# A change to a kernel

A Trainium2 kernel in Tile for eight cores. Each change is traced through the code before it is run; then its result is given, and at the end why.

## The kernel

This version passes the check below. Lines that stand in the diff are not repeated here, as marked.

~~~python
import concourse.bass as bass
import concourse.tile as tile
from concourse import mybir
BF = mybir.dt.bfloat16
F32 = mybir.dt.float32
ACTF = mybir.ActivationFunctionType
ALU = mybir.AluOpType
AX = mybir.AxisListType
NB = 2
S = 512
T = 4
D = 256
# ... lines 13 to 19 stand in the diff
    pass
def setup(tc, k, ins):
# ... lines 22 to 33 stand in the diff
        out=k.ident[:], in_=k.ident[:], compare_op=ALU.not_equal, fill=1.0,
        base=0, pattern=[[-1, 128]], channel_multiplier=1,
# ... lines 36 to 97 stand in the diff
    w1n = k.ov.tile([128, 18, D], BF, name="w1n", offset=38912)
    nc.sync.dma_start(out=w1n[:, 0:16, :], in_=ins["L0_ffn_W1"].rearrange("e i h -> i e h"))
# ... lines 100 to 111 stand in the diff
    wgn = k.stage.tile([16, D], BF, name="wgn")
    nc.sync.dma_start(out=wgn[:], in_=ins["L0_ffn_Wg"])
    ecb = c.tile([128, E], BF, name="ecb")
    nc.sync.dma_start(out=ecb[:], in_=ins["L0_ffn_bias_corr"].partition_broadcast(128))
    k.ecb = c.tile([128, E], F32, name="ecbf")
    nc.vector.tensor_copy(out=k.ecb[:], in_=ecb[:])
    k.wg = c.tile([128, 2, E], BF, name="wgT")
    ps = k.mm.tile([128, 1024], BF, name="mmps", tag="mm")
    for kk in range(2):
        nc.tensor.transpose(ps[:, kk * 16:(kk + 1) * 16], wgn[:, kk * 128:(kk + 1) * 128], k.ident[0:16, 0:16])
    nc.vector.tensor_copy(out=k.wg[:].rearrange("p k e -> p (k e)"), in_=ps[:, 0:32])
    k.w1 = c.tile([128, 18, 2, 128], BF, name="w1T")
    k.w2 = c.tile([128, 18, 2, 128], BF, name="w2T")
    n = 0
    order = [4, 0, 1, 2, 3]
    for g in order:
        e0, ne = g * 4, (4 if g < 4 else 2)
        for dst, src in ((k.w1, w1n), (k.w2, w2n)):
            ps = k.mm.tile([128, 8, 128], BF, name="mmps", tag="mm")
            for e in range(ne):
                for kk in range(2):
                    s = src[:, e0 + e, kk * 128:(kk + 1) * 128] if src is w1n else src[:, e0 + e, kk, :]
                    nc.tensor.transpose(ps[:, e * 2 + kk, :], s, k.ident[:])
            o = dst[:, e0:e0 + ne].rearrange("p e k i -> p (e k) i")
            if n % 2 == 0:
                nc.scalar.copy(out=o, in_=ps[:, 0:2 * ne])
# ... lines 138 to 143 stand in the diff
        out=k.lt[:], in_=k.lt[:], compare_op=ALU.is_gt, fill=0.0, base=0,
        pattern=[[1, 4], [-1, 4]], channel_multiplier=0,
    )
def setup_b(tc, k, ins):
    nc = tc.nc
    c = k.const
    wn = {}
    for nm in ("Wq", "Wk", "Wv", "Wg"):
        pool = k.stage if nm in ("Wq", "Wk") else c
# ... lines 153 to 170 stand in the diff
    wT = {}
    for nm in ("Wq", "Wk"):
        wT[nm] = k.stage.tile([128, 4, 2, 128], BF, name="T" + nm)
        ps = k.mm.tile([128, 8, 128], BF, name="mmps", tag="mm")
        for d in range(4):
            for kk in range(2):
                nc.tensor.transpose(ps[:, d * 2 + kk, :], wn[nm][:, kk, d * 128:(d + 1) * 128], k.ident[:])
        nc.scalar.copy(out=wT[nm][:].rearrange("p d k i -> p (d k) i"), in_=ps[:])
    k.M = c.tile([128, 2, D], BF, name="bM")
    for m in range(2):
        ps = k.mm.tile([128, 512], F32, name="mmps", tag="mm")
        for d in range(4):
            nc.tensor.matmul(
                ps[:, 0:D], lhsT=wT["Wq"][:, d, m, :], rhs=wT["Wk"][:, d].rearrange("p k i -> p (k i)"),
                start=d == 0, stop=d == 3,
# ... lines 186 to 205 stand in the diff
        out=k.cmask[:], in_=k.cmask[:], compare_op=ALU.is_ge, fill=-1e30, base=0,
        pattern=[[-1, 128]], channel_multiplier=1,
    )
def layernorm(tc, k, src, keep=False):
    nc = tc.nc
    st = k.small.tile([128, T, 6], F32, name="lnst")
    mv = k.small.tile([128, T, 2], F32, name="lnmv")
    for t in range(T):
        nc.vector.bn_stats(out=st[:, t, :], in_=src[:, t, :])
        nc.vector.bn_aggr(out=mv[:, t, :], in_=st[:, t, :])
    ve = k.small.tile([128, T], F32, name="lnve")
    nc.gpsimd.tensor_scalar(out=ve[:], in0=mv[:, :, 1], scalar1=EPS, scalar2=None, op0=ALU.add)
    rs = k.small.tile([128, T], F32, name="lnrs")
    nc.gpsimd.tensor_tensor(out=rs[:], in0=ve[:], in1=k.mhalf[:], op=ALU.pow)
    h = k.act.tile([128, T, D], BF, name="h")
    ps = k.mm.tile([128, 2, 512], BF, name="mmps", tag="mm")
    for t in range(T):
        nc.vector.tensor_scalar(
            out=h[:, t, :], in0=src[:, t, :], scalar1=mv[:, t, 0:1], scalar2=rs[:, t:t + 1],
            op0=ALU.subtract, op1=ALU.mult,
        )
        for kk in range(2):
            nc.tensor.transpose(ps[:, kk, t * 128:(t + 1) * 128], h[:, t, kk * 128:(kk + 1) * 128], k.ident[:])
    hT = k.act.tile([128, 2, 512], BF, name="hT")
    nc.scalar.copy(out=hT[:], in_=ps[:])
    return h, hT
def attn_a(tc, k, b):
    nc = tc.nc
    _, hT = layernorm(tc, k, k.xin[:, b])
    qT = k.act.tile([128, 4, 512], BF, name="qT", tag="a4b")
    kT = k.act.tile([128, 4, 512], BF, name="kT", tag="a4a")
    va = k.va[b]
    for t2 in range(2):
        ps = k.mm.tile([128, 2, D], F32, name="mmps", tag="mm")
        for t in range(2):
            for kk in range(2):
                tt = t2 * 2 + t
                nc.tensor.matmul(
                    ps[:, t, :], lhsT=hT[:, kk, tt * 128:(tt + 1) * 128], rhs=k.wv[:, kk, 512:768],
                    start=kk == 0, stop=kk == 1,
                )
        nc.vector.tensor_copy(
            out=va[:, 2 * t2:2 * t2 + 2, :, 0:16], in_=ps[:].rearrange("p t (h d) -> p t h d", d=16)
        )
    for hg in range(4):
        for dst, w, n in ((kT, k.wk, 4), (qT, k.wq, 0)):
            ps = k.mm.tile([128, 512], F32, name="mmps", tag="mm")
            for kk in range(2):
                nc.tensor.matmul(
                    ps[:], lhsT=w[:, kk, hg * 128:(hg + 1) * 128], rhs=hT[:, kk, :], start=kk == 0, stop=kk == 1
                )
            bias = k.qkb[:, n + hg:n + hg + 1]
            if n:
# ... lines 259 to 271 stand in the diff
                    for hh in range(2):
                        g = hp * 2 + hh
                        r = slice(32 * g, 32 * g + 16)
                        nc.tensor.matmul(
                            ps[:, hh, o:o + n], lhsT=kT[r, hg, j * 128:(j + 1) * 128],
                            rhs=qT[r, hg, j * 128:j * 128 + n], start=True, stop=True,
                            tile_position=(32 * g, 0),
# ... lines 279 to 300 stand in the diff
                    nc.gpsimd.affine_select(
# ... lines 302 to 320 stand in the diff
        ps = k.mm.tile([128, 512], F32, name="mmps", tag="mm")
        for h in range(NH):
            hg, g = divmod(h, 4)
            if hg == 0:
# ... lines 325 to 333 stand in the diff
                    start=n == 0, stop=n == len(blocks) - 1,
                )
        pv = ps[:, 0:272].rearrange("p (h d) -> p h d", d=17)
        rl = k.small.tile([128, NH, 1], F32, name="rl")
        nc.vector.reciprocal(out=rl[:], in_=pv[:, :, 16:17])
        nc.vector.tensor_tensor(
            out=cx[:, i, :].rearrange("p (h d) -> p h d", d=16), in0=pv[:, :, 0:16],
            in1=rl[:].to_broadcast([128, NH, 16]), op=ALU.mult,
        )
        for kk in range(2):
            nc.tensor.transpose(cps[:, kk, i * 128:(i + 1) * 128], cx[:, i, kk * 128:(kk + 1) * 128], k.ident[:])
    cT = k.act.tile([128, 2, 512], BF, name="cT", tag="a2y")
    nc.scalar.copy(out=cT[:], in_=cps[:])
    x1 = k.resp.tile([128, T, D], F32, name="x1", tag="x", bufs=5)
    for t2 in range(2):
        ps = k.mm.tile([128, 2, D], F32, name="mmps", tag="mm")
        for t in range(2):
            tt = t2 * 2 + t
            for kk in range(2):
                nc.tensor.matmul(
                    ps[:, t, :], lhsT=cT[:, kk, tt * 128:(tt + 1) * 128], rhs=k.wout[:, kk, :],
                    start=kk == 0, stop=kk == 1,
                )
        nc.vector.tensor_tensor(
            out=x1[:, 2 * t2:2 * t2 + 2, :], in0=ps[:], in1=k.res[b][:, 2 * t2:2 * t2 + 2, :], op=ALU.add
        )
    return x1
def router(tc, k, hT):
    nc = tc.nc
    v = nc.vector
    sm = k.small
    ps = k.mm.tile([128, 512], F32, name="mmps", tag="mm")
    for t in range(T):
        for kk in range(2):
            nc.tensor.matmul(
                ps[:, t * E:(t + 1) * E], lhsT=hT[:, kk, t * 128:(t + 1) * 128], rhs=k.wg[:, kk, :],
                start=kk == 0, stop=kk == 1,
            )
    s = sm.tile([128, T, E], F32, name="rs")
    nc.scalar.activation(out=s[:].rearrange("p t e -> p (t e)"), in_=ps[:, 0:T * E], func=ACTF.Exp, scale=-1.0)
    v.tensor_scalar(out=s[:], in0=s[:], scalar1=1.0, scalar2=None, op0=ALU.add)
    v.reciprocal(out=s[:], in_=s[:])
    c = sm.tile([128, T, E], F32, name="rc")
    v.tensor_tensor(out=c[:], in0=s[:], in1=k.ecb[:].unsqueeze(1).to_broadcast([128, T, E]), op=ALU.add)
    c4 = c[:].rearrange("p t (g x) -> p (t g) x", x=4)
    hl = sm.tile([128, 2, T * 4, 2], F32, name="rhl")
    v.tensor_tensor(out=hl[:, 0], in0=c4[:, :, 0:2], in1=c4[:, :, 2:4], op=ALU.max)
    v.tensor_tensor(out=hl[:, 1], in0=c4[:, :, 0:2], in1=c4[:, :, 2:4], op=ALU.min)
    t1 = sm.tile([128, 3, T * 4], F32, name="rt1")
    v.tensor_tensor(out=t1[:, 0], in0=hl[:, 0, :, 0], in1=hl[:, 0, :, 1], op=ALU.min)
    v.tensor_tensor(out=t1[:, 1:3], in0=hl[:, :, :, 0], in1=hl[:, :, :, 1], op=ALU.max)
    v.tensor_tensor(out=t1[:, 0], in0=t1[:, 0], in1=t1[:, 2], op=ALU.max)
    gs = sm.tile([128, T, 4], F32, name="rgs")
    v.tensor_tensor(out=gs[:].rearrange("p t g -> p (t g)"), in0=t1[:, 0], in1=t1[:, 1], op=ALU.add)
    ga = gs[:].unsqueeze(3).to_broadcast([128, T, 4, 4])
    gb = gs[:].unsqueeze(2).to_broadcast([128, T, 4, 4])
    gt = sm.tile([128, T, 4, 4], F32, name="rgt")
    eq = sm.tile([128, T, 4, 4], F32, name="req")
    v.tensor_tensor(out=gt[:], in0=gb, in1=ga, op=ALU.is_gt)
    v.tensor_tensor(out=eq[:], in0=gb, in1=ga, op=ALU.is_equal)
    v.tensor_tensor(out=eq[:], in0=eq[:], in1=k.lt[:].unsqueeze(1).to_broadcast([128, T, 4, 4]), op=ALU.mult)
    v.tensor_tensor(out=gt[:], in0=gt[:], in1=eq[:], op=ALU.add)
    gm = sm.tile([128, T * 4], F32, name="rgm")
    v.tensor_reduce(out=gm[:], in_=gt[:].rearrange("p t a b -> p (t a) b"), axis=AX.X, op=ALU.add)
    v.tensor_scalar(out=gm[:], in0=gm[:], scalar1=1.5, scalar2=None, op0=ALU.is_lt)
    arr = sm.tile([128, T, 20], F32, name="rarr")
    v.memset(arr[:, :, 16:20], -3e38)
    v.tensor_tensor(
        out=arr[:, :, 0:16].rearrange("p t (g x) -> p t g x", x=4),
        in0=c[:].rearrange("p t (g x) -> p t g x", x=4),
        in1=gm[:].rearrange("p (t g) -> p t g", g=4).unsqueeze(3).to_broadcast([128, T, 4, 4]), op=ALU.mult,
    )
    m8 = sm.tile([128, T, 8], F32, name="rm8")
    for t in range(T):
        v.max(out=m8[:, t, :], in_=arr[:, t, 0:16])
    v.memset(m8[:, :, 4:8], -3e38)
    rp = sm.tile([128, T, 20], F32, name="rrp")
    for t in range(T):
        v.match_replace(out=rp[:, t, :], in_to_replace=m8[:, t, :], in_values=arr[:, t, :], imm_value=1e30)
    w = sm.tile([128, T, E], F32, name="rw")
    v.scalar_tensor_tensor(out=w[:], in0=rp[:, :, 0:16], scalar=1e29, in1=s[:], op0=ALU.is_ge, op1=ALU.mult)
    sw = sm.tile([128, T], F32, name="rsw")
# ... lines 416 to 430 stand in the diff
    for q in range(2):
        cwb = k.ov.tile([128, 8, 512], BF, name="cwb", tag="cwb", bufs=3, offset=38912)
        nc.sync.dma_start(
            out=cwb[:].rearrange("p e t -> p (e t)"),
            in_=dr[8 * q:8 * q + 8, :].rearrange("e t -> (e t)").partition_broadcast(128),
        )
        out.append(cwb)
    return out
def ffn(tc, k, x, out_dt=F32, post=None):
# ... lines 440 to 455 stand in the diff
            nc.vector.tensor_tensor(out=hd[:], in0=r[:], in1=r[:], op=ALU.mult)
        else:
            e0 = 2 * (ep % 4)
            nc.vector.tensor_tensor(out=hd[:], in0=r[:], in1=cwb[ep // 4][:, e0:e0 + 2, :], op=ALU.mult)
            nc.vector.tensor_tensor(out=hd[:], in0=hd[:], in1=r[:], op=ALU.mult)
# ... lines 461 to 467 stand in the diff
                )
# ... lines 469 to 475 stand in the diff
    h, hT = layernorm(tc, k, x[:])
    xb = k.resp.tile([128, T, D], F32, name="xb", tag="x", bufs=5)
    nc.gpsimd.tensor_tensor(out=xb[:], in0=x[:], in1=k.bo[:].unsqueeze(1).to_broadcast([128, T, D]), op=ALU.add)
    qp = k.act.tile([128, 2, 512], BF, name="qp", tag="a2x")
    for m in range(2):
        ps = k.mm.tile([128, 512], F32, name="mmps", tag="mm")
        for kk in range(2):
            nc.tensor.matmul(ps[:], lhsT=k.M[:, kk, m * 128:(m + 1) * 128], rhs=hT[:, kk, :], start=kk == 0, stop=kk == 1)
# ... lines 484 to 492 stand in the diff
                     start=True, stop=False, skip_group_check=True)
    for i in range(T):
        sl = slice(i * 128, (i + 1) * 128)
        for kk in range(2):
            nc.tensor.matmul(ps[:, i, :], lhsT=qp[:, kk, sl], rhs=hT[:, kk, sl], start=False, stop=kk == 1, skip_group_check=True)
    nm = k.small.tile([128, T], F32, name="bnm")
    nc.vector.tensor_reduce(out=nm[:], in_=ps[:], axis=AX.X, op=ALU.max)
    sc = 512 ** -0.5
    nc.vector.tensor_scalar(out=nm[:], in0=nm[:], scalar1=-sc, scalar2=None, op0=ALU.mult)
    pe = k.act.tile([128, T, 128], BF, name="bpe")
    sm = k.small.tile([128, T], F32, name="bsm")
    for i in range(T):
        nc.scalar.activation(out=pe[:, i, :], in_=ps[:, i, :], func=ACTF.Exp, bias=nm[:, i:i + 1], scale=sc, accum_out=sm[:, i:i + 1])
    nc.vector.reciprocal(out=sm[:], in_=sm[:])
    nc.vector.tensor_tensor(out=pe[:], in0=pe[:], in1=sm[:].unsqueeze(2).to_broadcast([128, T, 128]), op=ALU.mult)
    pt = k.mm.tile([128, 4, 128], BF, name="mmps", tag="mm")
    for i in range(T):
        nc.tensor.transpose(pt[:, i, :], pe[:, i, :], k.ident[:])
    for i in range(T):
        nc.vector.tensor_copy(out=at[:, i, i * 128:(i + 1) * 128], in_=pt[:, i, :])
    for pack in (((0, 0), (2, 384)), ((1, 0),)):
        ps = k.mm.tile([128, 512], F32, name="mmps", tag="mm")
        for n, (j, o) in enumerate(pack):
            w = 512 - 128 * (j + 1)
            q = slice(128 * (j + 1), 512)
# ... lines 518 to 524 stand in the diff
    g = k.act.tile([128, 2, 512], BF, name="bgT", tag="a2y")
    for m in range(2):
        ps = k.mm.tile([128, 512], F32, name="mmps", tag="mm")
# ... lines 528 to 540 stand in the diff
        ds = slice(d * 128, (d + 1) * 128)
        ps = k.mm.tile([128, 512], F32, name="mmps", tag="mm")
        for kk in range(2):
            nc.tensor.matmul(ps[:], lhsT=k.bwg[:, kk, ds], rhs=hT[:, kk, :], start=kk == 0, stop=kk == 1)
        nc.scalar.activation(out=th[:, d, :], in_=ps[:], func=ACTF.Tanh, bias=k.bg[:, d:d + 1], scale=0.5)
        ps = k.mm.tile([128, 512], F32, name="mmps", tag="mm")
        for kk in range(2):
            nc.tensor.matmul(ps[:], lhsT=k.bwv[:, kk, ds], rhs=g[:, kk, :], start=kk == 0, stop=False)
        nc.tensor.matmul(ps[:], lhsT=k.bv[:, ds], rhs=rsum[:], start=False, stop=True)
        nc.vector.scalar_tensor_tensor(out=oT[:, d, :], in0=th[:, d, :], scalar=1.0, in1=ps[:], op0=ALU.add, op1=ALU.mult)
    x3 = k.resp.tile([128, T, D], F32, name="x3", tag="x", bufs=5)
    for t2 in range(2):
        ps = k.mm.tile([128, 2, D], F32, name="mmps", tag="mm")
        for t in range(2):
            tt = 2 * t2 + t
            for d in range(4):
                nc.tensor.matmul(ps[:, t, :], lhsT=oT[:, d, tt * 128:(tt + 1) * 128], rhs=k.bwo[:, d, :], start=d == 0, stop=d == 3)
        sl = slice(2 * t2, 2 * t2 + 2)
        nc.vector.tensor_tensor(out=x3[:, sl, :], in0=ps[:], in1=xb[:, sl, :], op=ALU.add)
    return x3
def gather(tc, k, b, y, out):
    nc = tc.nc
    every = k.ov.tile([128, 8, T * D], BF, name=f"every{b}", offset=16384 * b)
    with tc.collective(replica_groups=[list(range(8))], shared_outs=[every[:]], sems=1) as cc:
        (recv,) = cc.sems
        cc.remote_dma_broadcast_einops(
            every[:], y[:].rearrange("p t d -> p (t d)"), remote_sem=recv, repeat="R p f -> S p R f"
        )
        cc.wait_inc(recv, 16, acquire=[every[:]])
    for r in range(8):
        q = nc.sync if r % 2 == 0 else nc.scalar
        q.dma_start(
            out=out[2 * r + b].rearrange("(t p) d -> p t d", p=128),
            in_=every[:, r, :].rearrange("p (t d) -> p t d", d=D),
        )
def kernel(tc, ins, outs):
    nc = tc.nc
    ins = {n: t[tuple(slice(None) for _ in t.shape)] for n, t in ins.items()}
    k = K()
    from contextlib import ExitStack
    with ExitStack() as es:
        P = lambda **a: es.enter_context(tc.tile_pool(**a))
        k.const = P(name="const", bufs=1)
        k.ov = P(name="ov", bufs=1)
        k.stage = P(name="stage", bufs=1)
        k.act = P(name="act", bufs=2)
        k.small = P(name="small", bufs=2)
# ... lines 588 to 607 stand in the diff
~~~

## The check

Each version is built for the chip and then run in the instruction-level simulator with its race detector on. The run must end, and the outputs must be finite and agree with the reference within bounds. A version can fail by a data race, a semaphore race, a deadlock, NaN or inf, wrong values, a read of memory that it has not written, or a refusal by the build. The simulator fills memory that was never written with NaN and refuses most reads of bytes that still belong to an earlier tile. Tile gives a tile its slot at its first write; tiles of one tag take their slots in the order in which the code first writes them, while other ready work may be reordered; a deadlock over slots is found when the kernel is built.

## Change 1, to the kernel above

~~~diff
--- before.py
+++ after.py
@@ -13,7 +13,8 @@
 NH = 16
 E = 16
 EPS = 1e-5
-LW = 256
+LO = (0, 256, 640, 512)
+GO = (0, 512, 1024, 896)
 def input_shard_spec():
     return {"L0_attn_a_x": (("core_a", "core_b", "hbm"), None, None)}
 class K:
@@ -22,12 +23,11 @@
     nc = tc.nc
     c = k.const
     k.xin = c.tile([128, NB, T, D], BF, name="xin")
-    for b in range(NB):
-        nc.sync.dma_start(
-            out=k.xin[:, b], in_=ins["L0_attn_a_x"][b].rearrange("(t p) d -> p t d", p=128)
-        )
     wqkv = c.tile([128, 2, 768], BF, name="wqkv")
+    xv = ins["L0_attn_a_x"].rearrange("b (t p) d -> b p t d", p=128)
+    nc.sync.dma_start(out=k.xin[:, 0], in_=xv[0])
     nc.scalar.dma_start(out=wqkv[:], in_=ins["L0_attn_a_w_qkv"].rearrange("(k p) n -> p k n", p=128))
+    nc.sync.dma_start(out=k.xin[:, 1], in_=xv[1])
     k.ident = c.tile([128, 128], BF, name="ident")
     nc.gpsimd.memset(k.ident[:], 0.0)
     nc.gpsimd.affine_select(
@@ -36,62 +36,71 @@
     )
     k.mhalf = c.tile([128, T], F32, name="mhalf")
     nc.gpsimd.memset(k.mhalf[:], -0.5)
-    def bcast(ap, n, name, q):
-        t = c.tile([128, n], BF, name=name)
-        q.dma_start(out=t[:], in_=ap.partition_broadcast(128))
-        return t
+    k.band = c.tile([128, 192], BF, name="band")
+    nc.gpsimd.memset(k.band[:], 1.0)
+    nc.gpsimd.affine_select(
+        out=k.band[:], in_=k.band[:], compare_op=ALU.is_ge, fill=0.0, base=0,
+        pattern=[[1, 192]], channel_multiplier=-1,
+    )
+    nc.gpsimd.affine_select(
+        out=k.band[:], in_=k.band[:], compare_op=ALU.is_ge, fill=0.0, base=64,
+        pattern=[[-1, 192]], channel_multiplier=1,
+    )
+    k.band2 = c.tile([128, 320], BF, name="band2")
+    nc.vector.tensor_copy(out=k.band2[:, 0:128], in_=k.band[:, 0:128])
+    nc.vector.tensor_copy(out=k.band2[:, 128:320], in_=k.band[:])
+    bqkv = ins["L0_attn_a_b_qkv"]
     qkb = c.tile([128, 8], BF, name="qkb")
-    nc.gpsimd.memset(qkb[:], 0.0)
-    bqkv = ins["L0_attn_a_b_qkv"]
-    for g in range(4):
-        src = bqkv[0:512].rearrange("(qk t g d) -> g d (qk t)", qk=2, t=4, g=4)
-        with nc.allow_non_contiguous_dma("small bias"):
-            nc.gpsimd.dma_start(out=qkb[32 * g:32 * g + 16, :], in_=src[g])
+    nc.vector.memset(qkb[:], 0.0)
+    src = bqkv[0:512].rearrange("(qk t g d) -> g d (qk t)", qk=2, t=4, g=4)
+    with nc.allow_non_contiguous_dma("small bias"):
+        for g in range(4):
+            nc.sync.dma_start(out=qkb[32 * g:32 * g + 16, :], in_=src[g])
     k.qkb = c.tile([128, 8], F32, name="qkbf")
     nc.vector.tensor_scalar(out=k.qkb[:, 0:4], in0=qkb[:, 0:4], scalar1=0.25, scalar2=None, op0=ALU.mult)
     nc.vector.tensor_copy(out=k.qkb[:, 4:8], in_=qkb[:, 4:8])
     k.wq = c.tile([128, 2, 512], BF, name="wqpad")
     k.wk = c.tile([128, 2, 512], BF, name="wkpad")
-    nc.gpsimd.memset(k.wq[:], 0.0)
-    nc.gpsimd.memset(k.wk[:], 0.0)
     for kk in range(2):
-        nc.vector.tensor_scalar(
-            out=k.wq[:, kk].rearrange("p (h d) -> p h d", d=32)[:, :, 0:16],
-            in0=wqkv[:, kk, 0:256].rearrange("p (h d) -> p h d", d=16),
-            scalar1=0.25, scalar2=None, op0=ALU.mult,
-        )
-        nc.vector.tensor_copy(
-            out=k.wk[:, kk].rearrange("p (h d) -> p h d", d=32)[:, :, 0:16],
-            in_=wqkv[:, kk, 256:512].rearrange("p (h d) -> p h d", d=16),
-        )
+        for dst, o, sc in ((k.wk, 256, 1.0), (k.wq, 0, 0.25)):
+            nc.vector.tensor_scalar(
+                out=dst[:, kk].rearrange("p (h r d) -> p h r d", r=2, d=16),
+                in0=wqkv[:, kk, o:o + 256].rearrange("p (h d) -> p h d", d=16).unsqueeze(2).to_broadcast([128, NH, 2, 16]),
+                scalar1=sc, scalar2=None, op0=ALU.mult,
+            )
     k.wv = wqkv
+    k.va = [c.tile([128, T, NH, 17], BF, name=f"va{b}") for b in range(NB)]
+    for b in range(NB):
+        nc.vector.memset(k.va[b][:].rearrange("p t h d -> p (t h) d")[:, :, 16:17], 1.0)
+    k.pt = [k.ov.tile([128, 4, 896], BF, name=f"ptl{n}", offset=n * 7168) for n in range(4)]
+    k.ptl = [[k.pt[(3 * b + g) % 4] for g in range(3)] for b in range(NB)]
+def setup2(tc, k, ins):
+    nc = tc.nc
+    c = k.const
+    for p in k.pt:
+        for j in range(3):
+            nc.gpsimd.memset(p[:, :, LO[j] + 192:LO[j] + 256], 0.0)
+    bqkv = ins["L0_attn_a_b_qkv"]
     k.wout = c.tile([128, 2, D], BF, name="wout")
-    nc.scalar.dma_start(out=k.wout[:], in_=ins["L0_attn_a_w_out"].rearrange("(k p) n -> p k n", p=128))
-    k.boutb = bcast(ins["L0_attn_a_b_out"], D, "boutb", nc.scalar)
+    nc.sync.dma_start(out=k.wout[:], in_=ins["L0_attn_a_w_out"].rearrange("(k p) n -> p k n", p=128))
+    boutb = c.tile([128, D], BF, name="boutb")
+    nc.sync.dma_start(out=boutb[:], in_=ins["L0_attn_a_b_out"].partition_broadcast(128))
     bvc = c.tile([128, 2], BF, name="bvc")
     with nc.allow_non_contiguous_dma("small bias"):
-        nc.gpsimd.dma_start(out=bvc[:], in_=bqkv[512:768].rearrange("(k p) -> p k", p=128))
+        nc.sync.dma_start(out=bvc[:], in_=bqkv[512:768].rearrange("(k p) -> p k", p=128))
     bvb = c.tile([128, 2, 128], BF, name="bvb")
     nc.vector.tensor_copy(out=bvb[:], in_=bvc[:].unsqueeze(2).to_broadcast([128, 2, 128]))
     ps = k.mm.tile([128, 512], F32, name="mmps", tag="mm")
     for kk in range(2):
         nc.tensor.matmul(ps[:, 0:D], lhsT=bvb[:, kk, :], rhs=k.wout[:, kk, :], start=kk == 0, stop=kk == 1)
     k.b1 = c.tile([128, D], F32, name="b1")
-    nc.vector.tensor_tensor(out=k.b1[:], in0=ps[:, 0:D], in1=k.boutb[:], op=ALU.add)
+    nc.vector.tensor_tensor(out=k.b1[:], in0=ps[:, 0:D], in1=boutb[:], op=ALU.add)
     k.res = [k.resp.tile([128, T, D], F32, name=f"resA{b}", tag="x", bufs=5) for b in range(NB)]
     for b in range(NB):
         nc.gpsimd.tensor_tensor(
             out=k.res[b][:], in0=k.xin[:, b],
             in1=k.b1[:].unsqueeze(1).to_broadcast([128, T, D]), op=ALU.add,
         )
-    k.va = [c.tile([128, T, NH, 17], BF, name=f"va{b}") for b in range(NB)]
-    pt = [k.ov.tile([128, 4, 3 * LW + 128], BF, name=f"ptl{n}", offset=n * 7168) for n in range(4)]
-    k.ptl = [[pt[(3 * b + g) % 4] for g in range(3)] for b in range(NB)]
-    for b in range(NB):
-        nc.gpsimd.memset(k.va[b][:], 1.0)
-    for p in pt:
-        for j in range(3):
-            nc.gpsimd.memset(p[:, :, j * LW + 192:(j + 1) * LW], 0.0)
 def setup_ffn(tc, k, ins):
     nc = tc.nc
     c = k.const
@@ -100,12 +109,12 @@
     nc.sync.dma_start(out=w1n[:, 16:18, :], in_=ins["L0_ffn_Ws1"].rearrange("(e i) h -> i e h", e=2))
     w2n = k.ov.tile([128, 18, 2, 128], BF, name="w2n", offset=38912 + 9216)
     for m in range(2):
-        nc.scalar.dma_start(
+        nc.sync.dma_start(
             out=w2n[:, 0:16, m, :],
             in_=ins["L0_ffn_W2"].rearrange("e (m p) i -> m p e i", p=128)[m],
         )
     for m in range(2):
-        nc.scalar.dma_start(
+        nc.sync.dma_start(
             out=w2n[:, 16:18, m, :],
             in_=ins["L0_ffn_Ws2"].rearrange("(m p) (e i) -> m p e i", p=128, e=2)[m],
         )
@@ -138,6 +147,10 @@
             else:
                 nc.vector.tensor_copy(out=o, in_=ps[:, 0:2 * ne])
             n += 1
+    k.cwt = [c.tile([128, T, 128], BF, name=f"rcw{n}") for n in range(2)]
+    k.ncw = 0
+    for t in k.cwt:
+        nc.gpsimd.memset(t[:], 0.0)
     k.lt = c.tile([128, 4, 4], F32, name="ltm")
     nc.gpsimd.memset(k.lt[:], 1.0)
     nc.gpsimd.affine_select(
@@ -153,18 +166,17 @@
         wn[nm] = pool.tile([128, 2, 512], BF, name="b" + nm)
         nc.sync.dma_start(out=wn[nm][:], in_=ins["L0_attn_b_" + nm].rearrange("(k p) n -> p k n", p=128))
     k.bwv, k.bwg = wn["Wv"], wn["Wg"]
-    wo = k.stage.tile([128, 4, D], BF, name="bWo")
-    nc.sync.dma_start(out=wo[:], in_=ins["L0_attn_b_Wo"].rearrange("(k p) n -> p k n", p=128))
-    k.bwo = c.tile([128, 4, D], BF, name="bWoh")
-    nc.gpsimd.tensor_scalar(out=k.bwo[:], in0=wo[:], scalar1=0.5, scalar2=None, op0=ALU.mult)
+    k.bwo = c.tile([128, 4, D], BF, name="bWo")
+    nc.sync.dma_start(out=k.bwo[:], in_=ins["L0_attn_b_Wo"].rearrange("(k p) n -> p k n", p=128))
     cols = k.stage.tile([128, 3, 4], BF, name="bcols")
     with nc.allow_non_contiguous_dma("small bias"):
         for n, nm in enumerate(("bq", "bk", "bg")):
-            nc.gpsimd.dma_start(out=cols[:, n, :], in_=ins["L0_attn_b_" + nm].rearrange("(d p) -> p d", p=128))
+            nc.sync.dma_start(out=cols[:, n, :], in_=ins["L0_attn_b_" + nm].rearrange("(d p) -> p d", p=128))
     k.bg = c.tile([128, 4], F32, name="bbg")
     nc.vector.tensor_scalar(out=k.bg[:], in0=cols[:, 2, :], scalar1=0.5, scalar2=None, op0=ALU.mult)
-    k.bv = c.tile([1, 512], BF, name="bbv")
-    nc.sync.dma_start(out=k.bv[:], in_=ins["L0_attn_b_bv"].rearrange("(o n) -> o n", o=1))
+    k.bv = c.tile([128, 512], BF, name="bbv")
+    nc.gpsimd.memset(k.bv[:], 0.0)
+    nc.sync.dma_start(out=k.bv[0:1, :], in_=ins["L0_attn_b_bv"].rearrange("(o n) -> o n", o=1))
     bo = c.tile([128, D], BF, name="bbo")
     nc.sync.dma_start(out=bo[:], in_=ins["L0_attn_b_bo"].partition_broadcast(128))
     k.bo = bo
@@ -186,20 +198,28 @@
             )
         nc.vector.tensor_copy(out=k.M[:, m, :], in_=ps[:, 0:D])
     k.u = c.tile([128, 2], F32, name="bu")
-    k.w = c.tile([128, 2], BF, name="bw")
-    k.c0 = c.tile([1, 1], F32, name="bc0")
+    k.w = c.tile([128, 2, 128], BF, name="bw")
+    k.c0 = c.tile([128, 1], F32, name="bc0")
+    bqb = k.stage.tile([128, 4, 128], BF, name="bqb")
+    nc.vector.tensor_copy(out=bqb[:], in_=cols[:, 0, :].unsqueeze(2).to_broadcast([128, 4, 128]))
     for dst, nm, bcol in ((k.u, "Wk", 0), (k.w, "Wq", 1)):
         for m in range(2):
             ps = k.mm.tile([128, 512], F32, name="mmps", tag="mm")
             for d in range(4):
                 nc.tensor.matmul(ps[:, 0:1], lhsT=wT[nm][:, d, m, :], rhs=cols[:, bcol, d:d + 1], start=d == 0, stop=d == 3)
-            nc.vector.tensor_copy(out=dst[:, m:m + 1], in_=ps[:, 0:1])
+            if nm == "Wk":
+                nc.vector.tensor_copy(out=dst[:, m:m + 1], in_=ps[:, 0:1])
+            else:
+                nc.vector.tensor_copy(out=dst[:, m, :], in_=ps[:, 0:1].to_broadcast([128, 128]))
     ps = k.mm.tile([128, 512], F32, name="mmps", tag="mm")
     for d in range(4):
-        nc.tensor.matmul(ps[0:1, 0:1], lhsT=cols[:, 0, d:d + 1], rhs=cols[:, 1, d:d + 1], start=d == 0, stop=d == 3)
-    nc.vector.tensor_copy(out=k.c0[:], in_=ps[0:1, 0:1])
+        nc.tensor.matmul(ps[:, 0:1], lhsT=bqb[:, d, :], rhs=cols[:, 1, d:d + 1], start=d == 0, stop=d == 3)
+    nc.vector.tensor_copy(out=k.c0[:], in_=ps[:, 0:1])
     k.ones = c.tile([128, 128], BF, name="ones")
     nc.gpsimd.memset(k.ones[:], 1.0)
+    k.row0 = c.tile([128, 128], BF, name="row0")
+    nc.gpsimd.memset(k.row0[:], 0.0)
+    nc.gpsimd.memset(k.row0[0:1, :], 1.0)
     k.cmask = c.tile([128, 128], BF, name="cmask")
     nc.gpsimd.memset(k.cmask[:], 0.0)
     nc.gpsimd.affine_select(
@@ -259,13 +279,13 @@
                 nc.vector.tensor_scalar(out=dst[:, hg, :], in0=ps[:], scalar1=bias, scalar2=None, op0=ALU.add)
             else:
                 nc.scalar.activation(out=dst[:, hg, :], in_=ps[:], func=ACTF.Identity, bias=bias)
-    GO = (0, 512, 896, 1152)
     ptg = k.ov.tile([128, 4, 1280], BF, name=f"ptg{b}", offset=28672)
     for hg in range(4):
         packs = (((0, 512, 0),), ((1, 384, 0), (3, 128, 384)), ((2, 256, 0),)) if hg == 0 else (
-            ((0, 192, 0), (1, 192, 192)), ((2, 192, 0), (3, 128, 192)))
+            ((0, 192, 0), (1, 192, 192)), ((2, 192, 128), (3, 128, 0)))
         dst = ptg if hg == 0 else k.ptl[b][hg - 1]
         for pack in packs:
+            w = pack[-1][1] + pack[-1][2]
             for hp in range(2):
                 ps = k.big.tile([128, 2, 512], F32, name="bigps", tag="big")
                 for j, n, o in pack:
@@ -279,22 +299,15 @@
                         )
                 hs = slice(hp * 2, hp * 2 + 2)
                 if hg == 0:
-                    for j, n, o in pack:
-                        nc.scalar.activation(
-                            out=dst[:, hs, GO[j]:GO[j] + n], in_=ps[:, :, o:o + n], func=ACTF.Exp
-                        )
+                    o0 = GO[pack[0][0]]
+                    nc.scalar.activation(out=dst[:, hs, o0:o0 + w], in_=ps[:, :, 0:w], func=ACTF.Exp)
+                elif pack[0][0] == 0:
+                    nc.scalar.activation(
+                        out=dst[:, hs, 0:512].rearrange("p h (j n) -> p h j n", j=2)[:, :, :, 0:192],
+                        in_=ps[:, :, 0:384].rearrange("p h (j n) -> p h j n", j=2), func=ACTF.Exp,
+                    )
                 else:
-                    j0 = pack[0][0]
-                    if pack[1][1] == 192:
-                        nc.scalar.activation(
-                            out=dst[:, hs, j0 * LW:(j0 + 2) * LW].rearrange("p h (j n) -> p h j n", j=2)[:, :, :, 0:192],
-                            in_=ps[:, :, 0:384].rearrange("p h (j n) -> p h j n", j=2), func=ACTF.Exp,
-                        )
-                    else:
-                        for j, n, o in pack:
-                            nc.scalar.activation(
-                                out=dst[:, hs, j * LW:j * LW + n], in_=ps[:, :, o:o + n], func=ACTF.Exp
-                            )
+                    nc.scalar.activation(out=dst[:, hs, 512:832], in_=ps[:, :, 0:320], func=ACTF.Exp)
             if hg == 0:
                 for j, n, o in pack:
                     v = dst[:, :, GO[j]:GO[j] + 128]
@@ -302,19 +315,17 @@
                         out=v, in_=v, compare_op=ALU.is_ge, fill=0.0, base=0,
                         pattern=[[0, 4], [1, 128]], channel_multiplier=-1,
                     )
+            elif pack[0][0] == 0:
+                for g2 in range(2):
+                    v = dst[:, 2 * g2:2 * g2 + 2, 0:512].rearrange("p h (j n) -> p h j n", j=2)[:, :, :, 0:192]
+                    nc.vector.tensor_tensor(
+                        out=v, in0=v, in1=k.band[:].unsqueeze(1).unsqueeze(1).to_broadcast([128, 2, 2, 192]), op=ALU.mult
+                    )
             else:
-                for j, n, o in pack:
-                    v = dst[:, :, j * LW:j * LW + 128]
-                    nc.gpsimd.affine_select(
-                        out=v, in_=v, compare_op=ALU.is_ge, fill=0.0, base=0,
-                        pattern=[[0, 4], [1, 128]], channel_multiplier=-1,
-                    )
-                    m = 128 if j < 3 else 64
-                    v = dst[:, :, j * LW + 64:j * LW + 64 + m]
-                    nc.gpsimd.affine_select(
-                        out=v, in_=v, compare_op=ALU.is_ge, fill=0.0, base=0,
-                        pattern=[[0, 4], [-1, m]], channel_multiplier=1,
-                    )
+                v = dst[:, :, 512:832]
+                nc.vector.tensor_tensor(
+                    out=v, in0=v, in1=k.band2[:].unsqueeze(1).to_broadcast([128, 4, 320]), op=ALU.mult
+                )
     cx = k.act.tile([128, T, D], BF, name="cx", tag="a2x")
     cps = k.mm.tile([128, 2, 512], BF, name="mmps", tag="mm")
     for i in range(T):
@@ -325,9 +336,9 @@
                 blocks = [(ptg[:, g, GO[j] + (i - j) * 128:GO[j] + (i - j + 1) * 128], j) for j in range(i + 1)]
             else:
                 p = k.ptl[b][hg - 1]
-                blocks = [(p[:, g, i * LW:i * LW + 128], i)]
+                blocks = [(p[:, g, LO[i]:LO[i] + 128], i)]
                 if i:
-                    blocks.append((p[:, g, (i - 1) * LW + 128:i * LW], i - 1))
+                    blocks.append((p[:, g, LO[i - 1] + 128:LO[i - 1] + 256], i - 1))
             for n, (lhs, j) in enumerate(blocks):
                 nc.tensor.matmul(
                     ps[:, h * 17:(h + 1) * 17], lhsT=lhs, rhs=va[:, j, h, :],
@@ -416,15 +427,16 @@
     v.tensor_reduce(out=sw[:], in_=w[:], axis=AX.X, op=ALU.add)
     v.tensor_scalar(out=sw[:], in0=sw[:], scalar1=1e-20, scalar2=None, op0=ALU.add)
     v.reciprocal(out=sw[:], in_=sw[:])
-    cw = sm.tile([128, T, E], BF, name="rcw")
+    cw = k.cwt[k.ncw % 2]
+    k.ncw += 1
     v.scalar_tensor_tensor(
-        out=cw[:], in0=w[:], scalar=2.5, in1=sw[:].unsqueeze(2).to_broadcast([128, T, E]), op0=ALU.mult, op1=ALU.mult
+        out=cw[:, :, 0:E], in0=w[:], scalar=2.5, in1=sw[:].unsqueeze(2).to_broadcast([128, T, E]), op0=ALU.mult, op1=ALU.mult
     )
-    pt = k.mm.tile([16, 512], BF, name="mmps", tag="mm")
+    pt = k.mm.tile([128, 512], BF, name="mmps", tag="mm")
     for t in range(T):
         nc.tensor.transpose(pt[:, t * 128:(t + 1) * 128], cw[:, t, :], k.ident[:])
     cwT = sm.tile([16, 512], BF, name="rcwT")
-    v.tensor_copy(out=cwT[:], in_=pt[:])
+    v.tensor_copy(out=cwT[:], in_=pt[0:16, :])
     dr = k.dram.tile([16, 512], BF, name="cwd")
     nc.sync.dma_start(out=dr[:], in_=cwT[:])
     out = []
@@ -440,16 +452,16 @@
     nc = tc.nc
     h, hT = layernorm(tc, k, x[:])
     cwb = router(tc, k, hT)
-    acc = k.accp.tile([128, T, D], F32, name="acc")
+    acc = [k.mm.tile([128, 2, D], F32, name="mmps", tag="mm") for _ in range(2)]
     order = [8] + list(range(8))
     for n, ep in enumerate(order):
+        r = k.hid.tile([128, 2, 512], BF, name="hr")
         ps = k.big.tile([128, 2, 512], F32, name="bigps", tag="big")
         for e in range(2):
             for kk in range(2):
                 nc.tensor.matmul(
                     ps[:, e, :], lhsT=k.w1[:, ep * 2 + e, kk, :], rhs=hT[:, kk, :], start=kk == 0, stop=kk == 1
                 )
-        r = k.hid.tile([128, 2, 512], BF, name="hr")
         nc.scalar.activation(out=r[:], in_=ps[:], func=ACTF.Relu)
         hd = k.hid.tile([128, 2, 512], BF, name="hd")
         if ep == 8:
@@ -461,7 +473,7 @@
         for t in range(T):
             for e in range(2):
                 nc.tensor.matmul(
-                    acc[:, t, :], lhsT=hd[:, e, t * 128:(t + 1) * 128],
+                    acc[t // 2][:, t % 2, :], lhsT=hd[:, e, t * 128:(t + 1) * 128],
                     rhs=k.w2[:, ep * 2 + e].rearrange("p m h -> p (m h)"),
                     start=(n == 0 and e == 0 and t % 2 == 0), stop=(n == 8 and e == 1),
                     skip_group_check=True,
@@ -469,7 +481,7 @@
     y = k.resp.tile([128, T, D], out_dt, name="xf", tag="x" if out_dt == F32 else "xo", bufs=5 if out_dt == F32 else 2)
     for t2 in range(2):
         sl = slice(2 * t2, 2 * t2 + 2)
-        nc.vector.tensor_tensor(out=y[:, sl, :], in0=acc[:, sl, :], in1=x[:, sl, :], op=ALU.add)
+        nc.vector.tensor_tensor(out=y[:, sl, :], in0=acc[t2][:], in1=x[:, sl, :], op=ALU.add)
     return y
 def attn_b(tc, k, b, x):
     nc = tc.nc
@@ -484,9 +496,9 @@
         nc.scalar.activation(out=qp[:, m, :], in_=ps[:], func=ACTF.Identity, bias=k.u[:, m:m + 1])
     ps = k.mm.tile([128, 512], F32, name="mmps", tag="mm")
     for kk in range(2):
-        nc.tensor.matmul(ps[0:1, :], lhsT=k.w[:, kk:kk + 1], rhs=hT[:, kk, :], start=kk == 0, stop=kk == 1)
-    rT = k.small.tile([1, 512], BF, name="brT")
-    nc.vector.tensor_scalar(out=rT[:], in0=ps[0:1, :], scalar1=k.c0[:], scalar2=None, op0=ALU.add)
+        nc.tensor.matmul(ps[:], lhsT=k.w[:, kk, :], rhs=hT[:, kk, :], start=kk == 0, stop=kk == 1)
+    rT = k.act.tile([128, 512], BF, name="brT")
+    nc.vector.tensor_scalar(out=rT[:], in0=ps[:], scalar1=k.c0[:], scalar2=None, op0=ALU.add)
     at = k.ov.tile([128, 4, 512], BF, name=f"bat{b}", offset=28672 + 4096 * b)
     ps = k.mm.tile([128, 4, 128], F32, name="mmps", tag="mm")
     nc.tensor.matmul(ps[:], lhsT=k.ident[:], rhs=k.cmask[:].unsqueeze(1).to_broadcast([128, 4, 128]),
@@ -518,7 +530,7 @@
             for kk in range(2):
                 nc.tensor.matmul(ps[:, o:o + w], lhsT=hT[:, kk, j * 128:(j + 1) * 128], rhs=qp[:, kk, q],
                                  start=kk == 0, stop=False)
-            nc.tensor.matmul(ps[:, o:o + w], lhsT=k.ones[0:1, :], rhs=rT[:, q], start=False, stop=True)
+            nc.tensor.matmul(ps[:, o:o + w], lhsT=k.row0[:], rhs=rT[:, q], start=False, stop=True)
         for j, o in pack:
             w = 512 - 128 * (j + 1)
             nc.vector.tensor_copy(out=at[:, j, 128 * (j + 1):512], in_=ps[:, o:o + w])
@@ -528,13 +540,13 @@
         for j in range(T):
             nc.tensor.matmul(ps[:, j * 128:512], lhsT=h[:, j, m * 128:(m + 1) * 128], rhs=at[:, j, j * 128:512],
                              start=j == 0, stop=j == T - 1, skip_group_check=True)
-        nc.scalar.copy(out=g[:, m, :], in_=ps[:])
+        nc.scalar.mul(out=g[:, m, :], in_=ps[:], mul=0.5)
     ps = k.mm.tile([128, 512], F32, name="mmps", tag="mm")
     for j in range(T):
-        nc.tensor.matmul(ps[0:1, j * 128:512], lhsT=k.ones[:, 0:1], rhs=at[:, j, j * 128:512],
+        nc.tensor.matmul(ps[:, j * 128:512], lhsT=k.ones[:], rhs=at[:, j, j * 128:512],
                          start=j == 0, stop=j == T - 1, skip_group_check=True)
-    rsum = k.small.tile([1, 512], BF, name="brs")
-    nc.vector.tensor_copy(out=rsum[:], in_=ps[0:1, :])
+    rsum = k.act.tile([128, 512], BF, name="brs")
+    nc.scalar.mul(out=rsum[:], in_=ps[:], mul=0.5)
     th = k.act.tile([128, 4, 512], BF, name="bth", tag="a4a")
     oT = k.act.tile([128, 4, 512], BF, name="boT", tag="a4b")
     for d in range(4):
@@ -588,20 +600,19 @@
         k.resp = P(name="resp", bufs=2)
         k.hid = P(name="hid", bufs=3)
         k.dram = P(name="dramp", bufs=2, space=bass.MemoryType.DRAM)
-        k.mm = P(name="mm", bufs=2, space=bass.MemoryType.PSUM)
+        k.mm = P(name="mm", bufs=4, space=bass.MemoryType.PSUM)
         k.big = P(name="big", bufs=2, space=bass.MemoryType.PSUM)
-        k.accp = P(name="accp", bufs=1, space=bass.MemoryType.PSUM)
         setup(tc, k, ins)
         x = [None, None]
+        setup2(tc, k, ins)
         x[0] = attn_a(tc, k, 0)
         setup_ffn(tc, k, ins)
         x[1] = attn_a(tc, k, 1)
         x[0] = ffn(tc, k, x[0])
         setup_b(tc, k, ins)
+        x[0] = attn_b(tc, k, 0, x[0])
         x[1] = ffn(tc, k, x[1])
-        x[0] = attn_b(tc, k, 0, x[0])
         x[1] = attn_b(tc, k, 1, x[1])
-        y = ffn(tc, k, x[0], BF)
-        gather(tc, k, 0, y, outs[0])
-        y = ffn(tc, k, x[1], BF)
-        gather(tc, k, 1, y, outs[0])
+        for b in range(NB):
+            y = ffn(tc, k, x[b], BF)
+            gather(tc, k, b, y, outs[0])
~~~

### Trace

1. Hunks in order.
   - Constants: `LW` goes; `LO` and a module-level `GO` arrive.
   - `setup`: `xin` loads split; `band`, `band2` new; `qkb` memset moves to VectorE and its loads to `nc.sync`; `wq`/`wk` filled by broadcast; `va` memset only in column 16; `k.pt` moved up.
   - `setup2`: zero strips of `k.pt`, `wout`, `b1`, `res`.
   - `setup_ffn`: `w2n` queue changes; `k.cwt` is new.
   - `setup_b`: `bwo` is unscaled; `bv`, `w`, `c0` grow to 128 wide; `bqb`, `row0` new.
   - `attn_a`: repacked exp and masks on VectorE.
   - `router`: `cw` is a persistent 128-wide tile and `pt` is 128 partitions.
   - `ffn`: `acc` is two `mm` tiles.
   - `attn_b`: `rT`, `rsum` 128 rows; 0.5 moves to `g` and `rsum`.
   - `kernel`: `mm` bufs 4, `accp` removed, `attn_b(0)` before `ffn(x[1])`.

2. Global probabilities, `ptg` 1280 wide. The packs give w = 512, 128+384 = 512, and 256. Exp destinations are 0:512, 512:1024 and 1024:1280. Block 1 sits at 512:896, block 3 at `GO[3]` = 896:1024, block 2 at `GO[2]` = 1024:1280. Reads use `GO[j] + (i - j) * 128`; for i=3, j=2 that is 1152:1280, inside block 2. The causal select works on `GO[j]:GO[j]+128`, the diagonal block each time. Consistent.

3. Local probabilities, 896 wide. Pack `((0,192,0),(1,192,192))` goes to 0:192 and 256:448. Pack `((2,192,128),(3,128,0))` puts block 3 in PSUM 0:128 and block 2 in 128:320, copied to 512:832, so block 3 is at 512:640 = `LO[3]` and block 2 at 640:832 = `LO[2]`. Here w is 128, but only the `hg == 0` branch uses it. Zero strips are 192:256, 448:512, 832:896. Reads: i=0 uses 0:128; i=1 uses 256:384 and 128:256; i=2 uses 640:768 and 384:512; i=3 uses 512:640 and 768:896. Every byte has a writer, and no exp or mask touches a strip, so tiles 0 and 1, reused by batch 1 through `(3 * b + g) % 4`, keep their zeros.

4. Mask meaning. The first select of `band` keeps column ≥ partition, the second keeps 64 − column + partition ≥ 0. The old code kept column ≥ partition on 0:128 and column − 64 ≤ partition from 64 on. Outside those ranges each condition holds by itself. `band2` is band[0:128] for block 3, then the whole band for block 2, the order of 512:832. Both factors are finite, and the in-place multiply uses one identical pattern for input and output, so no shifted overlap arises.

5. `wq`/`wk`. The output view is [128,16,2,16] and the input [128,16,2 (step 0),16]: three free dimensions on both sides. All 512 columns are written per kk, so the removed memsets leave no gap. Columns 16..31 of each head now copy the head instead of zero; can they reach the scores? The matmuls use `r = slice(32 * g, 32 * g + 16)`, so those rows are never contracted. The bias there is zero from the `qkb` memset.

6. `va`: the memset writes 16:17 of all 64 (t,h) rows; `va[:, 2 * t2:2 * t2 + 2, :, 0:16]` for t2 = 0, 1 writes the rest before the PV matmuls. No unwritten byte remains.

7. DMAs moved off gpsimd. A cast would be illegal there, as the Trainium skill page on DMA ties casts to SWDGE. The destinations are bf16; `bv`, `ecb`, `wqkv` and x already come through HWDGE into bf16 tiles. The dtype of `b_qkv`, `bq`, `bk`, `bg` is not printed, but their siblings are uncast, so a cast is unlikely. Element-wise descriptors are few (16 by 8, 128 by 2 or 4), and the context for non-contiguous loads wraps each.

8. PSUM. `mm` has 4 slots of one bank, `big` 2 slots of two banks: 8 banks, all of them. Each `acc` tile is 2·256·4 = 2048 bytes, one bank. t=0, e=0 starts tile 0 and clears its bank; t=1, e=0 has `start` false, finds clear bits and overwrites; later trips accumulate. t=2 starts tile 1 in another bank. The row0 and rsum groups each open one start per bank and write disjoint or nested columns in the right order.

9. Can `acc` deadlock `mm`? Before it come `layernorm`'s ps, the router's ps and `pt`, all evacuated by copies that do not need `acc`. After its first write, `ffn` needs only `big` tiles until the adds into `y` free it. The first trip is ep=8 and needs no `cwb`. Phases after it may use two other slots or wait for the release. In `attn_a`, `cps` lives across the i loop, with one ps beside it. No cycle.

10. Tag "x", 5 slots. First writes: resA0, resA1, x1_0, x1_1, xf0, xb0, x3_0, xf1, xb1, x3_1. The sixth to tenth each need one of the five slots free: resA0, resA1 and x1_0 die with x1_0, x1_1 and xf0; x1_1 dies with xf1, before xb1; xf0 dies with attn_b(0). The swap of `attn_b(0)` and `ffn(x[1])` is therefore safe.

11. Router. `cwt` is zeroed after `attn_a(0)` and before any router. Calls alternate 0,1,0,1 and write only 0:16. Transposes take [128,128] and write `pt[:, t*128:...]`; the copy reads `pt[0:16, :]`. Columns 16..127 stay zero, no NaN.

12. attn_b algebra. `k.w` repeats one column 128 times, so every row of ps is w·h; `c0` is bq·bk on all partitions through `bqb`. `row0` has ones in row 0 only, so `row0.T @ rT` gives rT's row 0 on every partition, the old `ones[0:1]` product. `ones` 128 wide puts the column sums on all rows of `rsum`; `bv` is zero except row 0, zeroed whole before the DMA to `k.bv[0:1, :]`, overlap Tile orders. Scaling: old 0.5 in `bwo` becomes 0.5 on `g` and on `rsum`, covering both terms of ps, and `(th + 1) * ps` is linear. 0.5 is exact in bf16 barring underflow.

13. SBUF per partition.
    - const: 50,880 (w1T and w2T 18,432; the rest 32,448).
    - ov: 38,912 + 3·8,192 = 63,488.
    - stage: 9,760.
    - act: 2·19,456 = 38,912.
    - small: about 8,000.
    - resp: 20,480 + 4,096 = 24,576.
    - hid: 12,288.
    - Total: 207,904.

    The limit is 224 KiB − 16 KiB = 212,992, leaving 5,088. The growth over the old version is about 2.5 KiB. Fits.

14. Engine rules. GpSimd touches `band`, `cwt`, `row0`, `pt`, all SBUF. VectorE's broadcast from `ps[:, 0:1]` has one PSUM input; ScalarE reads PSUM and writes SBUF in `scalar.mul`. No narrow PSUM write is added outside transposes, whose runs are even.

15. Weighing. No step left a fault. The riskiest new access is the i=3 read of `LO[2] + 128:LO[2] + 256` = 768:896, closed by the exp into 512:832 plus the memset of `LO[j] + 192:LO[j] + 256`; next is `acc` in the `mm` tag, closed by step 9. Leftover doubt is the SBUF margin and unseen bias dtypes. The forecast is a pass.

Verdict before the run: it passes the check (chance of passing: 88 in 100).

### Result

The version passed the check.

## Why change 1 passed

A near version read memory that it had not written, or went out of bounds:

~~~text
concourse.bass_interp.WorkerFailure: Worker process crashed during simulation: 1 (exit code 1), 2 (exit code 1), 3 (exit code 1), 4 (exit code 1), 5 (exit code 1), 6 (exit code 1), 7 (exit code 1), 8 (exit code 1)
Worker 1 raised RuntimeError: Attempt to read data for psum tensor mmps_330 (id: 29) accessed memory that's potentially conflicting with
- mmps_268 (line 290, id: 13)
(The other workers' errors are in this exception's `raised`, and on stderr.)
~~~

From that version to this one (the hunks that bear on the fault; 2 others are left out):

~~~diff
--- before.py
+++ after.py
@@ -283,27 +283,30 @@
     for hg in range(4):
         packs = (((0, 512, 0),), ((1, 384, 0), (3, 128, 384)), ((2, 256, 0),)) if hg == 0 else (
-            ((0, 192, 0), (1, 192, 192)), ((3, 128, 0), (2, 192, 128)))
+            ((0, 192, 0), (1, 192, 192)), ((2, 192, 128), (3, 128, 0)))
         dst = ptg if hg == 0 else k.ptl[b][hg - 1]
         for pack in packs:
             w = pack[-1][1] + pack[-1][2]
-            for g in range(4):
-                ps = k.mm.tile([128, 512], F32, name="mmps", tag="mm")
-                r = slice(32 * g, 32 * g + 16)
+            for hp in range(2):
+                ps = k.big.tile([128, 2, 512], F32, name="bigps", tag="big")
                 for j, n, o in pack:
-                    nc.tensor.matmul(
-                        ps[:, o:o + n], lhsT=kT[r, hg, j * 128:(j + 1) * 128],
-                        rhs=qT[r, hg, j * 128:j * 128 + n], start=True, stop=True,
-                        tile_position=(32 * g, 0),
-                    )
+                    for hh in range(2):
+                        g = hp * 2 + hh
+                        r = slice(32 * g, 32 * g + 16)
+                        nc.tensor.matmul(
+                            ps[:, hh, o:o + n], lhsT=kT[r, hg, j * 128:(j + 1) * 128],
+                            rhs=qT[r, hg, j * 128:j * 128 + n], start=True, stop=True,
+                            tile_position=(32 * g, 0),
+                        )
+                hs = slice(hp * 2, hp * 2 + 2)
                 if hg == 0:
                     o0 = GO[pack[0][0]]
-                    nc.scalar.activation(out=dst[:, g, o0:o0 + w], in_=ps[:, 0:w], func=ACTF.Exp)
-                elif pack[1][1] == 192:
+                    nc.scalar.activation(out=dst[:, hs, o0:o0 + w], in_=ps[:, :, 0:w], func=ACTF.Exp)
+                elif pack[0][0] == 0:
                     nc.scalar.activation(
-                        out=dst[:, g, 0:512].rearrange("p (j n) -> p j n", j=2)[:, :, 0:192],
-                        in_=ps[:, 0:384].rearrange("p (j n) -> p j n", j=2), func=ACTF.Exp,
+                        out=dst[:, hs, 0:512].rearrange("p h (j n) -> p h j n", j=2)[:, :, :, 0:192],
+                        in_=ps[:, :, 0:384].rearrange("p h (j n) -> p h j n", j=2), func=ACTF.Exp,
                     )
                 else:
-                    nc.scalar.activation(out=dst[:, g, 512:832], in_=ps[:, 0:320], func=ACTF.Exp)
+                    nc.scalar.activation(out=dst[:, hs, 512:832], in_=ps[:, :, 0:320], func=ACTF.Exp)
             if hg == 0:
                 for j, n, o in pack:
@@ -313,5 +316,5 @@
                         pattern=[[0, 4], [1, 128]], channel_multiplier=-1,
                     )
-            elif pack[1][1] == 192:
+            elif pack[0][0] == 0:
                 for g2 in range(2):
                     v = dst[:, 2 * g2:2 * g2 + 2, 0:512].rearrange("p h (j n) -> p h j n", j=2)[:, :, :, 0:192]
~~~

The easiest place to break was which exp branch the second local pack takes. The pack `((2, 192, 128), (3, 128, 0))` writes PSUM columns 128:320 and 0:128, so 320 columns per head. The branch for the first pack reads `ps[:, :, 0:384]`. The test `elif pack[0][0] == 0` sends only the pack starting at block 0 there; block 2 heads the second, which takes the `else` and reads `ps[:, :, 0:320]`, all written.

In the near version the packs are `((0, 192, 0), (1, 192, 192))` and `((3, 128, 0), (2, 192, 128))`, and the test is `pack[1][1] == 192`. It holds for both, so the second pack is read at `ps[:, 0:384]`. Columns 320:384 of the tile were not written and still belong to an earlier tile of tag "mm". The message fits: a read of mmps_330 met mmps_268, which line 290, `ps = k.mm.tile(...)` in that loop, made. The message does not name the reading instruction; likely it is this exp.

The rule, that most reads of bytes that still belong to an earlier tile are refused, is the check's; the mismatch is in the code. In the kernel before the change, `((2, 192, 0), (3, 128, 192))` gave `pack[1][1]` = 128, so the old test was safe there.

On a chip. No chip run of this version is shown, and a pass in the simulator leaves that open.

The trace in hindsight. The forecast was right. Step 3 decided it: it placed block 3 in PSUM 0:128, block 2 in 128:320 and the copy in 512:832, so written and read columns agree. It did not quote the selector `pack[0][0] == 0`, on which that rests.

Step 8 is false in "each open one start per bank": for the pack `((0, 0), (2, 384))`, `start=kk == 0` opens a group at 0:384 and another at 384:512, two in one bank. It is harmless, as the first group ends before the second starts.

Step 13 recounts to 207,904 bytes, about 4,900 under the limit. Step 7 guessed the bias dtypes. The result settles the space and dtype doubts of step 15.

To carry over. When packed blocks change order and a branch picks the evacuation width from a pack entry, evaluate the branch test for every pack, and compare the columns it reads with the columns that pack's matmuls wrote.
